# A change to a kernel

A Trainium2 kernel in raw Bass. Each change is traced through the code before it is run; then its result is given, and at the end why.

## The inputs

From the reference program:

~~~python
kernel_name = 'mk_seq_preln_d2_jaxref_r8_9810e1'
~~~

The reference program's inputs, by name, type and shape:

~~~text
L0_attn_x: float32 [1, 2048, 128]
L0_attn_wq: float32 [1024, 128]
L0_attn_wk: float32 [256, 128]
L0_attn_wv: float32 [256, 128]
L0_attn_wo: float32 [128, 1024]
L0_attn_q_norm_w: float32 [64]
L0_attn_k_norm_w: float32 [64]
L0_ffn_router_w: float32 [128, 16]
L0_ffn_router_b: float32 [16]
L0_ffn_w_gate: float32 [16, 128, 176]
L0_ffn_w_up: float32 [16, 128, 176]
L0_ffn_w_down: float32 [16, 176, 128]
L0_ffn_sw_gate: float32 [128, 176]
L0_ffn_sw_up: float32 [128, 176]
L0_ffn_sw_down: float32 [176, 128]
L1_attn_ln1_g: float32 [128]
L1_attn_ln1_b: float32 [128]
L1_attn_w_qkv: float32 [128, 384]
L1_attn_alpha_head: float32 [16]
L1_attn_w_out: float32 [128, 128]
L1_attn_ln2_g: float32 [128]
L1_attn_ln2_b: float32 [128]
L1_attn_w1: float32 [128, 1024]
L1_attn_b1: float32 [1024]
L1_attn_w2: float32 [1024, 128]
L1_attn_b2: float32 [128]
L1_attn_alpha: float32 []
L1_ffn_w_in: float32 [512, 128]
L1_ffn_w_out: float32 [128, 256]
L1_ffn_w1: float32 [512, 128]
L1_ffn_w2: float32 [8, 128, 256]
L1_ffn_wg: float32 [2, 128]
L1_ffn_we: float32 [8, 128]
L1_ffn_gb: float32 [2]
L1_ffn_eb: float32 [8]
~~~

## The kernel

This version passes the check below. Parts that the changes do not touch are left out, as marked.

~~~python
from contextlib import ExitStack
import numpy as np
import concourse.bass as bass
from concourse import mybir
F32 = mybir.dt.float32
BF16 = mybir.dt.bfloat16
I32 = mybir.dt.int32
ALU = mybir.AluOpType
ACT = mybir.ActivationFunctionType
AX_X = mybir.AxisListType.X
ds = bass.ds
P = 128
D = 128
T = 2048
NT = T // P
BLK = 512
NB = T // BLK
# ... lines 18 to 26 left out
H1, DK1, TOPK = 16, 8, 64
# ... lines 28 to 46 left out
def constants(nc, c, sem):
    ones_ready, picked = sem("const_ones"), sem("const_picked")
    with nc.Block() as block:
# ... lines 50 to 64 left out
        def _(pool):
            steps = [0]
            done = sem("const_step")
            def pick(t, pattern, base, mult, op, fill):
                if steps[0]:
                    pool.wait_ge(done, steps[0])
                pool.affine_select(out=t, in_=t, compare_op=op, fill=fill, base=base, pattern=pattern,
                                   channel_multiplier=mult).then_inc(done, 1)
                steps[0] += 1
            pool.wait_ge(ones_ready, 1)
            pick(c["ident"][:], [[-1, P]], 0, 1, ALU.is_equal, 0.0)
            pick(c["sel8"][:], [[-8, H1]], 0, 1, ALU.is_ge, 0.0)
            pick(c["sel8"][:], [[8, H1]], 7, -1, ALU.is_ge, 0.0)
            pick(c["strict"][:], [[1, P]], -1, -1, ALU.is_ge, 0.0)
            pick(c["halfdiag"][:, 0:64], [[0, 64]], 63, -1, ALU.is_ge, 0.0)
            pick(c["halfdiag"][:, 64:128], [[0, 64]], -64, 1, ALU.is_ge, 0.0)
            for k in range(2):
                v = c["sumsel"][:, k]
                pick(v[0:64], [[-1, 9]], -32 * k, 1, ALU.is_equal, 0.0)
                pick(v[64:128], [[-1, 9]], -32 * k, 1, ALU.is_equal, 0.0)
            for n in range(2):
                m = c["maskf"][:, n]
                pick(m, [[0, 2], [-1, SPAN]], WIN0, 1, ALU.is_ge, NEG)
                pick(m, [[0, 2], [1, SPAN]], -1, -1, ALU.is_ge, NEG)
            pick(c["maskf"][:, 0], [[0, 2], [1, SPAN]], -WIN0, 0, ALU.is_ge, NEG)
            pool.wait_ge(done, steps[0])
            pool.sem_inc(picked, 1)
def norm_tokens(nc, c, sem, tag, src, dst, dst_t, psum, gain=None, shift=None, load=None):
# ... lines 93 to 96 left out
    with ExitStack() as ctx:
# ... lines 98 to 109 left out
        def _(dve):
# ... lines 111 to 118 left out
            for i in range(NT):
                dve.tensor_scalar(dst[:, i], src[:, i], mv[:, i, 0:1], rstd[:, i:i + 1],
                                  ALU.subtract, ALU.mult).then_inc(normed, 1)
# ... lines 122 to 145 left out
def window_project(nc, c, sem, ap, w, hn_t, ps):
# ... lines 147 to 151 left out
    with ExitStack() as ctx:
# ... lines 153 to 161 left out
        def _(sp):
            sp.dma_start(wq[:], ap["wq"]).then_inc(loaded, 16)
            sp.dma_start(wkv[:], ap["wkv"]).then_inc(loaded, 16)
            for half in range(2):
                rows = slice(half * HD0, (half + 1) * HD0)
# ... lines 167 to 266 left out
def window_attend(nc, c, sem, ap, w, x, ps):
    UN = 8
# ... lines 269 to 273 left out
    with ExitStack() as ctx:
# ... lines 275 to 284 left out
        top = [sb(f"w_top{b}", [P, 2]) for b in range(2)]
# ... lines 286 to 313 left out
        def _(pe):
            def scores(k, u, b, early, first_tile):
                r = slice((u % 2) * HD0, (u % 2 + 1) * HD0)
# ... lines 317 to 367 left out
            def output(n, u):
                if u in (2, 4):
                    turn_y(n, u // 2 - 1)
                elif u == 6:
                    project(n, range(4))
                elif u == 7:
                    project(n, range(4, 8))
            def pair(t, first, last):
                for b in range(2):
                    n = 2 * t + b
                    for u in range(UN):
# ... lines 379 to 382 left out
                        elif not (last and b == 1):
# ... lines 384 to 391 left out
                        elif not at_start:
# ... lines 393 to 407 left out
        def _(dve):
# ... lines 409 to 414 left out
            def norm(n, b):
# ... lines 416 to 420 left out
                for g in range(2):
                    last = dve.tensor_tensor(y[:, 8 * g:8 * g + 8], ps_y[:, g].rearrange("p (h d) -> p h d", h=8),
                                             rden[:, 8 * g:8 * g + 8].unsqueeze(2).to_broadcast([P, 8, HD0]), ALU.mult)
# ... lines 424 to 428 left out
            def pair(t, first):
                for b in range(2):
                    n = 2 * t + b
                    for u in range(UN):
# ... lines 433 to 437 left out
                        dve.reduce_max(top[u % 2][:], ps_s[:, S_BANK[u], 0:2 * SPAN].rearrange("p (m s) -> p m s", m=2),
                                       AX_X).then_inc(m_ready, 1)
# ... lines 440 to 442 left out
                        dve.scalar_tensor_tensor(out=nbias[u % 2][:], in0=top[u % 2][:], scalar=-1.0,
# ... lines 444 to 495 left out
def route_top2(nc, c, sem, ap, hn_t, weight, ps):
# ... lines 497 to 499 left out
    with ExitStack() as ctx:
# ... lines 501 to 505 left out
        top8, total = sb("r_t8", [P, NT, 8]), sb("r_tot", [P, NT])
# ... lines 507 to 509 left out
        def _(sp):
            sp.dma_start(rw[:], ap["router_w"]).then_inc(loaded, 16)
            sp.dma_start(rb[:], ap["router_b"].to_broadcast([P, EN])).then_inc(loaded, 16)
        @block.tensor
        def _(pe):
# ... lines 515 to 521 left out
            for j in range(NT - 1):
                n = NT - 1 - j
                last = pe.matmul(ps[:, 1, (j + 1) * EN:NT * EN].rearrange("p (i e) -> p i e", e=EN), onesb[:],
                                 maskb[:, j:j + 1].to_broadcast([P, n, EN]), start=False, stop=(n == 1),
# ... lines 526 to 532 left out
        def _(dve):
# ... lines 534 to 538 left out
            def spread(t):
                return t.unsqueeze(2).to_broadcast([P, NT, EN])
# ... lines 541 to 543 left out
            then(dve.tensor_tensor(logit[:], ps[:, 0, 0:NT * EN].rearrange("p (i e) -> p i e", e=EN),
                                   rb[:].unsqueeze(1).to_broadcast([P, NT, EN]), ALU.add))
# ... lines 546 to 548 left out
            dve.tensor_tensor(maskb[:], logit[:], spread(top8[:, :, 1]), ALU.is_ge).then_inc(masked, 1)
            dve.tensor_tensor(prob[:], logit[:], spread(top8[:, :, 0]), ALU.subtract).then_inc(shifted, 1)
            dve.tensor_tensor(mask[:], logit[:], spread(top8[:, :, 1]), ALU.is_ge)
            dve.wait_ge(exped, 1)
            then(dve.reduce_sum(total[:], prob[:], AX_X))
            then(dve.reciprocal(total[:], total[:]))
            then(dve.tensor_tensor(prob[:], prob[:], spread(total[:]), ALU.mult))
            then(dve.tensor_tensor(picked[:], prob[:], mask[:], ALU.mult))
            then(dve.reduce_sum(pair_sum[:], picked[:], AX_X))
# ... lines 558 to 561 left out
            dve.scalar_tensor_tensor(out=weight[:, :, 0:EN], in0=ps[:, 1, 0:NT * EN].rearrange("p (i e) -> p i e", e=EN),
                                     scalar=float(CAP0), in1=picked[:], op0=ALU.is_lt, op1=ALU.mult)
            dve.memset(weight[:, :, EN:EN + 1], 1.0)
def experts0(nc, c, sem, ap, x, hn, hn_t, weight, ps):
# ... lines 566 to 568 left out
    with ExitStack() as ctx:
# ... lines 570 to 580 left out
        def _(sp):
            def load(n, b, e):
                def at(t):
                    return t[e] if isinstance(e, int) else t[ds(e, 1)].rearrange("a p f -> (a p) f")
                sp.dma_start(wgu[b][:], at(ap["w_gu"])).then_inc(loaded[b], 16)
                sp.dma_start(wd0[b][:], at(ap["w_d0"])).then_inc(loaded[b], 16)
                sp.dma_start(wd1[b][:], at(ap["w_d1"])).then_inc(loaded[b], 16)
# ... lines 588 to 597 left out
        def _(pe):
# ... lines 599 to 613 left out
            def expert(n, b, first, last):
                for j in range(NB):
# ... lines 616 to 620 left out
                    elif not last:
# ... lines 622 to 684 left out
def attention_inputs(nc, c, sem, ap, y_t, v_all, nt0, sd0, parts, ps):
# ... lines 686 to 691 left out
    with ExitStack() as ctx:
# ... lines 693 to 695 left out
        q_t, k_t, prod = sb("i_q", [P, T]), sb("i_k", [P, T]), sb("i_prod", [P, T])
# ... lines 697 to 701 left out
        qp = [sb(f"i_qp{n}", [P, T], BF16) for n in range(3)]
        kp = [sb(f"i_kp{n}", [P, T], BF16) for n in range(3)]
        q_res, k_res = sb("i_qres", [P, T]), sb("i_kres", [P, T])
# ... lines 705 to 728 left out
            pe.wait_ge(step, 1)
            for i in range(NT):
                last = pe.matmul(ps[:, 0, 0:D + 1], k_tok[:, i, 0:D], k_tok[:, i], start=(i == 0), stop=(i == NT - 1))
            last.then_inc(cov_ready, 1)
            pe.wait_ge(cov_taken, 1)
            for b in range(NB):
                pe.matmul(ps[:, 1 + b], cov[:], q_t[:, b * BLK:(b + 1) * BLK], start=True, stop=True).then_inc(turned, 1)
            for i in range(NT):
                pe.wait_ge(multiplied, i // TPB + 1)
                pe.matmul(ps[:, 5, i * H1:(i + 1) * H1], q_t[:, i * P:(i + 1) * P], k_sel[:], start=True, stop=True)
                last = pe.matmul(ps[:, 6, i * H1:(i + 1) * H1], prod[:, i * P:(i + 1) * P], c["sel8"][:],
                                 start=True, stop=True)
            last.then_inc(moment, 1)
        @block.scalar
        def _(act):
            for b in range(NB):
                act.wait_ge(projected, b + 1)
                act.mul(q_t[:, b * BLK:(b + 1) * BLK], ps[:, b], DK1 ** -0.5).then_inc(evacuated, 1)
            for b in range(NB):
                act.wait_ge(projected, NB + b + 1)
                act.copy(k_t[:, b * BLK:(b + 1) * BLK], ps[:, 4 + b]).then_inc(evacuated, 1)
            for i in range(NT):
                act.wait_ge(kv_ready, i + 1)
                act.copy(k_tok[:, i, 0:D], ps[:, i % 8, 0:D])
                act.copy(v_all[:, i], ps[:, i % 8, D:2 * D]).then_inc(kv_taken, 1)
            act.wait_ge(var_ready, 1)
            act.activation(sd0[:], var[:], ACT.Sqrt).then_inc(sd_ready, 1)
        @block.vector
        def _(dve):
            n = [0]
            def then(ins):
                n[0] += 1
                ins.then_inc(step, 1)
                dve.wait_ge(step, n[0])
            dve.memset(k_tok[:, :, D:D + 1], 1.0)
            then(dve.tensor_copy(block8[:].rearrange("p (h e) -> p h e", e=DK1),
                                 c["sel8"][:].unsqueeze(2).to_broadcast([P, H1, DK1])))
            dve.wait_ge(evacuated, NB)
            dve.tensor_copy(qp[0][:], q_t[:]).then_inc(q_split, 1)
            dve.wait_ge(q_split, 1)
            then(dve.tensor_tensor(q_res[:], q_t[:], qp[0][:], ALU.subtract))
            dve.tensor_copy(qp[1][:], q_res[:]).then_inc(q_split, 1)
            dve.wait_ge(q_split, 2)
            then(dve.tensor_tensor(q_res[:], q_res[:], qp[1][:], ALU.subtract))
            dve.tensor_copy(qp[2][:], q_res[:]).then_inc(q_split, 1)
            dve.wait_ge(cov_ready, 1)
            dve.scalar_tensor_tensor(out=cov[:], in0=ps[:, 0, 0:D], scalar=1.0 / T, in1=block8[:],
                                     op0=ALU.mult, op1=ALU.mult)
            dve.scalar_tensor_tensor(out=k_sel[:], in0=ps[:, 0, D:D + 1].to_broadcast([P, H1]), scalar=1.0 / T,
                                     in1=c["sel8"][:], op0=ALU.mult, op1=ALU.mult).then_inc(cov_taken, 1)
            for b in range(NB):
                dve.wait_ge(turned, b + 1)
                dve.tensor_tensor(prod[:, b * BLK:(b + 1) * BLK], ps[:, 1 + b], q_t[:, b * BLK:(b + 1) * BLK],
                                  ALU.mult).then_inc(multiplied, 1)
            dve.wait_ge(moment, 1)
            then(dve.tensor_copy(mean[:].rearrange("p (h i) -> p i h", h=H1),
                                 ps[:, 5, 0:NT * H1].rearrange("p (i h) -> p i h", h=H1)))
            then(dve.tensor_tensor(mu2[:], mean[:], mean[:], ALU.mult))
            then(dve.tensor_tensor(var[:].rearrange("p (h i) -> p i h", h=H1),
                                   ps[:, 6, 0:NT * H1].rearrange("p (i h) -> p i h", h=H1),
                                   mu2[:].rearrange("p (h i) -> p i h", h=H1), ALU.subtract))
            dve.tensor_scalar(var[:], var[:], 1e-30, None, ALU.max).then_inc(var_ready, 1)
            dve.wait_ge(sd_ready, 1)
            dve.scalar_tensor_tensor(out=nt0[:], in0=sd0[:], scalar=-Z0, in1=mean[:], op0=ALU.mult, op1=ALU.subtract)
        @block.gpsimd
        def _(pool):
            pool.wait_ge(evacuated, 2 * NB)
            pool.tensor_scalar(kp[0][:], k_t[:], 0.0, 1.0, ALU.add, ALU.mult).then_inc(k_split, 1)
            pool.wait_ge(k_split, 1)
            pool.tensor_tensor(k_res[:], k_t[:], kp[0][:], ALU.subtract).then_inc(ks, 1)
            pool.wait_ge(ks, 1)
            pool.tensor_scalar(kp[1][:], k_res[:], 0.0, 1.0, ALU.add, ALU.mult).then_inc(k_split, 1)
            pool.wait_ge(k_split, 2)
            pool.tensor_tensor(k_t[:], k_res[:], kp[1][:], ALU.subtract).then_inc(ks, 1)
# ... lines 803 to 810 stand in the diff
    set_up = sem("f_setup")
    s_filled, s_moved, near_filled, near_read = sem("f_sfilled"), sem("f_smoved"), sem("f_nfilled"), sem("f_nread")
    c0_done, t1_ready, c1_done = sem("f_c0"), sem("f_t1"), sem("f_c1")
    t2_ready, c2_done = sem("f_t2"), sem("f_c2")
    sorted_, bounded, settled, chain = sem("f_sorted"), sem("f_bound"), sem("f_settled"), sem("f_chain")
    with ExitStack() as ctx:
        def sb(name, shape, dt=F32):
            return ctx.enter_context(nc.sbuf_tensor(name, shape, dt))
        qs, ks = sb("f_q", [P, H1, T], BF16), sb("f_k", [P, H1, T], BF16)
        search = ctx.enter_context(ExitStack())
        def tb(name, shape, dt=F32):
            return search.enter_context(nc.sbuf_tensor(name, shape, dt))
        s = [tb(f"f_s{b}", [P, T]) for b in range(RING)]
        sign = [s[b][:].bitcast(BF16)[:, 0:T] for b in range(RING)]
        unused = [tb(f"f_unused{b}", [P, T], BF16) for b in range(2)]
        reject = tb("f_reject", [P, P], BF16)
        ones = tb("f_ones", [P, 1], BF16)
        cand = [tb(f"f_cand{b}", [P, 8 * LISTS]) for b in range(2)]
        ranks = tb("f_rank", [P, DEPTH])
        top = [tb(f"f_top{b}", [P, GROUP, DEPTH]) for b in range(KEPT)]
        bound = [tb(f"f_bound{b}", [P, GROUP]) for b in range(KEPT)]
        c0, c1, b1, gap = tb("f_c0s", [P, NT]), tb("f_c1s", [P, NT]), tb("f_b1s", [P, NT]), tb("f_gap", [P, NT])
# ... lines 833 to 839 stand in the diff
            for g in range(4):
                for n in range(TERMS):
                    sp.wait_ge(q_cleared, g + 1)
                    sp.wait_ge(k_cleared, g + 1)
                    rows = slice(n * DK1, (n + 1) * DK1)
                    hs = slice(4 * g, 4 * g + 4)
                    for st, part in ((qs, parts["q"][n // 3]), (ks, parts["k"][n % 3])):
                        src = part.rearrange("(h d) t -> d h t", d=DK1)
                        sp.dma_start(st[rows, hs], src[:, hs]).then_inc(loads[g], 16)
            for g in range(4):
                sp.wait_ge(loads[g], 32 * TERMS)
                hs = slice(4 * g, 4 * g + 4)
                sp.dma_start(stacks["q"][hs].rearrange("h r t -> r h t"), qs[0:KROWS, hs]).then_inc(imaged, 16)
                sp.dma_start(stacks["k"][hs].rearrange("h r t -> r h t"), ks[0:KROWS, hs]).then_inc(imaged, 16)
            sp.wait_ge(imaged, 128)
        @block.tensor
        def _(pe):
            def score(bank, h, i, j, alone):
                return pe.matmul(ps[:, bank + j], qs[:, ds(h, 1), i * P:(i + 1) * P].rearrange("p a q -> p (a q)"),
                                 ks[:, ds(h, 1), j * BLK:(j + 1) * BLK].rearrange("p a q -> p (a q)"),
                                 start=alone, stop=True, skip_group_check=not alone)
            def fill_scores(h, i, first):
                if not first:
                    pe.wait_ge(s_moved, NT * h + i)
                for j in range(NB):
                    last = score(0, h, i, j, True)
                last.then_inc(s_filled, 1)
            def fill_near(h, i, first):
                t = NT * h + i
                for j in range(NB):
                    if not first:
                        pe.wait_ge(near_read, LISTS * t - LISTS + 2 * j + 2)
                    pe.matmul(ps[:, NB + j], reject[:], ones[:].to_broadcast([P, BLK]), start=True, stop=False,
                              skip_group_check=True)
                pe.wait_ge(c2_done, t + 1)
                for j in range(NB):
                    pe.matmul(ps[:, NB + j], reject[:], sign[i % RING][:, j * BLK:(j + 1) * BLK], start=False, stop=False,
                              skip_group_check=True)
                for j in range(NB):
                    score(NB, h, i, j, False).then_inc(near_filled, 1)
            def run(h, first=False, last=False):
                for i in range(NT):
                    if i >= 3:
                        fill_near(h, i - 3, first and i == 3)
                    elif not first:
                        fill_near(h - 1, NT + i - 3, False)
                    if i + 1 < NT:
                        fill_scores(h, i + 1, False)
                    elif not last:
                        fill_scores(h + 1, 0, False)
            pe.wait_ge(set_up, 1)
            pe.wait_ge(loads[0], 32 * TERMS)
            fill_scores(0, 0, True)
            run(0, first=True)
            with pe.Fori(1, 3) as h:
                run(h)
            for g in range(1, 4):
                pe.wait_ge(loads[g], 32 * TERMS)
            with pe.Fori(3, H1 - 1) as h:
                run(h)
            run(H1 - 1, last=True)
            for i in range(NT - 3, NT):
                fill_near(H1 - 1, i, False)
        @block.scalar
        def _(act):
            def count0(h, i, first):
                t = NT * h + i
                act.wait_ge(s_moved, t + 1)
                if not first:
                    act.wait_ge(c0_done, t)
                act.activation(unused[0][:], s[i % RING][:], ACT.Sign, bias=nt0[:, ds(t, 1)],
                               accum_out=c0[:, i:i + 1]).then_inc(c0_done, 1)
            def count1(h, i, first):
                t = NT * h + i
                act.wait_ge(t1_ready, t + 1)
                if not first:
                    act.wait_ge(c1_done, t)
                act.activation(unused[1][:], s[i % RING][:], ACT.Sign, bias=b1[:, i:i + 1],
                               accum_out=c1[:, i:i + 1]).then_inc(c1_done, 1)
            def count2(h, i):
                t = NT * h + i
                act.wait_ge(t2_ready, t + 1)
                act.activation(sign[i % RING], s[i % RING][:], ACT.Sign, bias=nt0[:, ds(t, 1)],
                               accum_out=c2[:, ds(t, 1)]).then_inc(c2_done, 1)
            def run(h, first):
                for i in range(NT):
                    if i >= 3:
                        count2(h, i - 3)
                    elif not first:
                        count2(h - 1, NT + i - 3)
                    if i >= 1:
                        count1(h, i - 1, first and i == 1)
                    elif not first:
                        count1(h - 1, NT - 1, False)
                    count0(h, i, first and i == 0)
            run(0, True)
            with act.Fori(1, H1) as h:
                run(h, False)
            count2(H1 - 1, NT - 3)
            count1(H1 - 1, NT - 1, False)
            count2(H1 - 1, NT - 2)
            count2(H1 - 1, NT - 1)
        @block.vector
        def _(dve):
            for g in range(4):
                dve.memset(qs[64:P, 4 * g:4 * g + 4].rearrange("p h t -> p (h t)").bitcast(F32), 0.0).then_inc(q_cleared, 1)
            for j in range(DEPTH):
                dve.memset(ranks[:, j:j + 1], float(j))
            dve.memset(ones[:], 1.0)
            dve.memset(minus1[:], -1.0)
            dve.tensor_scalar(reject[:], c["identb"][:], -REJECT, None, ALU.mult).then_inc(set_up, 1)
            def move(t):
                dve.wait_ge(s_filled, t + 1)
                if t >= RING:
                    dve.wait_ge(near_filled, NB * (t - RING + 1))
                dve.tensor_scalar(s[t % RING][:], ps[:, 0:NB].rearrange("p a k -> p (a k)"), 1.0, None, ALU.mult, ALU.max,
                                  accum_out=mx_all[:, t:t + 1]).then_inc(s_moved, 1)
            def largest(t, n):
                if n == 0 and t >= 2:
                    dve.wait_ge(sorted_, 3 * (t - 1))
                if n % 2 == 0:
                    dve.wait_ge(near_filled, NB * t + n // 2 + 1)
                dve.max(cand[t % 2][:, 8 * n:8 * n + 8],
                        ps[:, NB + n // 2, (n % 2) * PART:(n % 2 + 1) * PART]).then_inc(near_read, 1)
# ... lines 964 to 970 stand in the diff
                g = t // GROUP
                if r:
                    dve.wait_ge(sorted_, 3 * t + 2)
                dve.max(top[g % KEPT][:, t % GROUP, 8 * r:8 * r + 8], cand[t % 2][:]).then_inc(sorted_, 1)
            def drop(t):
# ... lines 976 to 996 stand in the diff
                pool.memset(ks[64:P, 4 * g:4 * g + 4].rearrange("p h t -> p (h t)").bitcast(F32), 0.0).then_inc(k_cleared, 1)
            pool.wait_ge(k_cleared, 4)
            pool.wait_ge(set_up, 1)
            count = [0]
            def do(ins):
                ins.then_inc(chain, 1)
                count[0] += 1
                pool.wait_ge(chain, count[0])
            def tt(out, a, b, op):
# ... lines 1006 to 1016 stand in the diff
                two(gap[:, i:i + 1], u[:], -0.25 / AIM, sd0[:, t:t + 1], ALU.add, ALU.mult)
# ... lines 1018 to 1024 stand in the diff
                two(inv[:], den[:], den[:], 0.004, ALU.mult, ALU.add)
                tt(inv[:], inv[:], minus1[:], ALU.pow)
                two(inv[:], inv[:], den[:], gap[:, i:i + 1], ALU.mult, ALU.mult)
                two(cross[:], c0[:, i:i + 1], -WANT, over[:], ALU.add, ALU.mult)
                two(inv[:], sd0[:, t:t + 1], SLOPE, inv[:], ALU.mult, ALU.add)
# ... lines 1030 to 1076 stand in the diff
    far_ready, summed, flagged, numbered, scored, chosen, step = (sem("far_" + n) for n in (
        "found", "summed", "flagged", "numbered", "scored", "chosen", "step"))
    tiles = H1 * NT
    rounds = TOPK // 8
    with ExitStack() as ctx:
        def sb(name, shape, dt=F32):
            return ctx.enter_context(nc.sbuf_tensor("far_" + name, shape, dt))
        far, ones = sb("rows", [P, tiles]), sb("ones", [P, 1])
        number, left = sb("number", [1, tiles]), sb("left", [1, tiles])
        last8, total = sb("last8", [1, 8]), sb("total", [1, 1])
        how_many, tile, head = sb("how_many", [1, 1], I32), sb("tile", [1, 1], I32), sb("head", [1, 1], I32)
        top8 = [sb(f"top{r}", [P, 8]) for r in range(rounds + 1)]
        mid, work = sb("mid", [P, 1]), sb("work", [P, T])
        block = ctx.enter_context(nc.Block())
        @block.gpsimd
        def _(pool):
            pool.iota(number[:], [[1, tiles]], base=1, channel_multiplier=0,
                      allow_small_or_imprecise_dtypes=True).then_inc(numbered, 1)
        @block.tensor
        def _(pe):
            pe.wait_ge(far_ready, 1)
            pe.matmul(ps[0:1, 0, 0:tiles], ones[:], far[:], start=True, stop=True).then_inc(summed, 1)
            pe.wait_ge(flagged, 1)
            n = pe.value_load(how_many[0:1, 0:1], min_val=0, max_val=tiles)
            with pe.Fori(0, n):
                pe.wait_ge(chosen, 1)
                pe.sem_clear(chosen)
                t = pe.value_load(tile[0:1, 0:1], min_val=0, max_val=tiles - 1)
                h = pe.value_load(head[0:1, 0:1], min_val=0, max_val=H1 - 1)
                for j in range(4):
                    last = pe.matmul(ps[:, 4 + j], qs[:].rearrange("p h t -> p (h t)")[:, ds(t * P, P)],
                                     ks[:, ds(h, 1), j * BLK:(j + 1) * BLK].rearrange("p a q -> p (a q)"),
                                     start=True, stop=True)
                last.then_inc(scored, 1)
        @block.vector
        def _(dve):
            steps = [0]
            def then(ins):
                steps[0] += 1
                ins.then_inc(step, 1)
                dve.wait_ge(step, steps[0])
            dve.memset(ones[:], 1.0)
            dve.tensor_scalar(far[:], flags[:], 0.5, None, ALU.is_gt).then_inc(far_ready, 1)
            dve.wait_ge(numbered, 1)
            dve.wait_ge(summed, 1)
            then(dve.tensor_scalar(left[:], ps[0:1, 0, 0:tiles], 0.0, None, ALU.is_gt))
            then(dve.reduce_sum(total[:], left[:], AX_X))
            then(dve.tensor_tensor(left[:], left[:], number[:], ALU.mult))
            dve.tensor_copy(how_many[:], total[:]).then_inc(flagged, 1)
            dve.wait_ge(flagged, 1)
            n = dve.value_load(how_many[0:1, 0:1], min_val=0, max_val=tiles)
            with dve.Fori(0, n):
                dve.sem_clear(step)
                steps[0] = 0
                then(dve.max(last8[:], left[:]))
                then(dve.tensor_scalar(total[:], last8[:, 0:1], 1.0 / NT, -0.5 / NT - 0.5, ALU.mult, ALU.add))
                dve.tensor_copy(head[:], total[:])
                dve.tensor_scalar(tile[:], last8[:, 0:1], -1.0, None, ALU.add).then_inc(chosen, 1)
                then(dve.scalar_tensor_tensor(out=left[:], in0=left[:], scalar=last8[:, 0:1], in1=left[:],
                                              op0=ALU.is_lt, op1=ALU.mult))
                dve.wait_ge(scored, 1)
                dve.sem_clear(scored)
                t = dve.value_load(tile[0:1, 0:1], min_val=0, max_val=tiles - 1)
                then(dve.tensor_copy(work[:], ps[:, 4:8].rearrange("p a s -> p (a s)")))
                for r in range(rounds):
                    then(dve.max(top8[r][:], work[:]))
                    then(dve.match_replace(work[:], top8[r][:], work[:], NEG))
                then(dve.max(top8[rounds][:], work[:]))
                then(dve.tensor_tensor(mid[:], top8[rounds - 1][:, 7:8], top8[rounds][:, 0:1], ALU.add))
                then(dve.tensor_scalar(thr[:, ds(t, 1)], mid[:], 0.5, None, ALU.mult))
def shift_rows(nc, c, sem, thr, mx_all, shifts, ps):
    step, turned, taken, split, stored = sem("s_step"), sem("s_turn"), sem("s_taken"), sem("s_split"), sem("s_stored")
    with ExitStack() as ctx:
        def sb(name, shape, dt=F32):
            return ctx.enter_context(nc.sbuf_tensor(name, shape, dt))
# ... lines 1152 to 1155 left out
        def _(dve):
            dve.tensor_tensor(thr[:], thr[:], mx_all[:], ALU.min).then_inc(step, 1)
# ... lines 1158 to 1160 left out
            dve.tensor_tensor(res[:], neg[:], part[0][:], ALU.subtract).then_inc(step, 1)
# ... lines 1162 to 1164 left out
            dve.tensor_tensor(neg[:], res[:], part[1][:], ALU.subtract).then_inc(step, 1)
# ... lines 1166 to 1168 left out
        def _(pe):
            pe.wait_ge(step, 1)
            for n, src in enumerate((mx_all, thr)):
# ... lines 1172 to 1187 left out
def blend_heads(nc, c, sem, ap, stacks, shifts, v_all, o_all, ps):
    UN, QB = NT, NB
    BATCH, PER_GROUP, KEPT = 4, UN // 4, 8
# ... lines 1191 to 1196 left out
    with ExitStack() as ctx:
        def sb(name, shape, dt=F32):
            return ctx.enter_context(nc.sbuf_tensor(name, shape, dt))
        k_m = [sb(f"b_km{b}", [P, T], BF16) for b in range(2)]
        k_th = [sb(f"b_kt{b}", [P, T], BF16) for b in range(2)]
        q = [sb(f"b_q{b}", [P, T], BF16) for b in range(2)]
        v9 = [sb(f"b_v9{b}", [P, NT, 32]) for b in range(2)]
        e = [sb(f"b_e{b}", [P, BLK]) for b in range(KEPT)]
        em = [sb(f"b_em{b}", [P, BLK]) for b in range(KEPT)]
# ... lines 1206 to 1211 left out
        def _(sp):
            sp.dma_start(gate_raw[:], ap["alpha_head"].to_broadcast([P, H1])).then_inc(gate_in, 16)
            sp.wait_ge(zeroed, 6)
            def load(h, b):
                def at(t):
                    return t[h] if isinstance(h, int) else t[ds(h, 1)].rearrange("a r t -> (a r) t")
                sp.dma_start(k_m[b][0:KROWS], at(stacks["k"])).then_inc(loaded[b], 16)
                sp.dma_start(q[b][0:KROWS], at(stacks["q"])).then_inc(loaded[b], 16)
# ... lines 1220 to 1222 left out
                sp.dma_start(k_th[b][0:KROWS], at(stacks["k"])).then_inc(loaded[b], 16)
# ... lines 1224 to 1242 left out
        def _(pe):
# ... lines 1244 to 1260 left out
            def weigh(k, b, j):
                pe.wait_ge(exp_done, k + BATCH)
                for c in range(BATCH):
# ... lines 1264 to 1267 left out
                    pe.matmul(ps[g:g + 32, 6], v9[b][:, n], e[n % KEPT][:], start=at_first, stop=at_last)
                    last = pe.matmul(ps[g + 32:g + 64, 6], v9[b][:, n], em[n % KEPT][:], start=at_first, stop=at_last)
# ... lines 1270 to 1277 left out
            def group(h, qb, b, early, b_prev):
                g = QB * h + qb
                for p in range(PER_GROUP):
# ... lines 1281 to 1288 left out
                    elif not early:
# ... lines 1290 to 1308 left out
        def _(act):
# ... lines 1310 to 1316 left out
            def group(g, early):
                for j in range(UN):
                    k = UN * g + j
                    act.wait_ge(m_ready, k + 1)
                    if j % BATCH == 0 and not (early and j < KEPT):
                        act.wait_ge(pv_done, PER_GROUP * g + (j - KEPT) // BATCH + 1)
                    act.activation(e[j % KEPT][:], ps[:, M_BANK[j % BATCH]], ACT.Exp).then_inc(exp_done, 1)
# ... lines 1324 to 1330 left out
        def _(dve):
# ... lines 1332 to 1351 left out
            def finish(h, n):
# ... lines 1353 to 1356 left out
                elif n == 1:
                    dve.wait_ge(fin, base + 1)
                    dve.tensor_tensor(rden[:], rden[:], gate[:, ds(h, 1)].to_broadcast([P, NT, 2]), ALU.mult).then_inc(fin, 1)
                elif n == 2:
                    dve.wait_ge(fin, base + 2)
                    for s in range(2):
                        last = dve.tensor_tensor(part[s][:], od[:, :, s, 0:DK1],
                                                 rden[:, :, s].unsqueeze(2).to_broadcast([P, NT, DK1]), ALU.mult)
# ... lines 1365 to 1368 left out
            def group(h, qb, early, head_start):
                g = QB * h + qb
                for j in range(UN):
# ... lines 1372 to 1374 left out
                    if j % BATCH == 0 and not (early and j < KEPT):
                        dve.wait_ge(pv_done, PER_GROUP * g + (j - KEPT) // BATCH + 1)
                    dve.scalar_tensor_tensor(out=em[j % KEPT][:], in0=ps[:, T_BANK[j % BATCH]], scalar=0.0, in1=e[j % KEPT][:],
                                             op0=ALU.is_ge, op1=ALU.mult).then_inc(mask_done, 1)
# ... lines 1379 to 1392 left out
def project_heads(nc, c, sem, ap, o_all, y, ps):
    loaded, turned, taken, made = sem("j_loaded"), sem("j_turned"), sem("j_taken"), sem("j_made")
    with ExitStack() as ctx:
        def sb(name, shape, dt=F32):
            return ctx.enter_context(nc.sbuf_tensor(name, shape, dt))
        w, alpha, o_t = sb("j_w", [P, D]), sb("j_alpha", [P, 1]), sb("j_ot", [P, T])
        block = ctx.enter_context(nc.Block())
        @block.sync
        def _(sp):
            sp.dma_start(w[:], ap["w_out"]).then_inc(loaded, 16)
            sp.dma_start(alpha[:], ap["alpha"].to_broadcast([P, 1])).then_inc(loaded, 16)
# ... lines 1404 to 1428 left out
def mlp1(nc, c, sem, ap, x, y, z_t, ps):
    CH = HID1 // P
    loaded, up, hid, down, read, step = sem("m_loaded"), sem("m_up"), sem("m_hid"), sem("m_down"), sem("m_read"), sem("m_step")
    with ExitStack() as ctx:
# ... lines 1433 to 1439 left out
        def _(sp):
            for out, in_ in ((w1, ap["w1"]), (b1, ap["b1"]), (w2, ap["w2"])):
                sp.dma_start(out[:], in_).then_inc(loaded, 16)
            sp.dma_start(b2[:], ap["b2"].to_broadcast([P, D])).then_inc(loaded, 16)
            sp.dma_start(alpha[:], ap["alpha"].to_broadcast([P, 1])).then_inc(loaded, 16)
# ... lines 1445 to 1479 left out
        def _(dve):
# ... lines 1481 to 1484 left out
            dve.tensor_tensor(x[:], x[:], b2[:].unsqueeze(1).to_broadcast([P, NT, D]), ALU.add).then_inc(step, 1)
# ... lines 1486 to 1491 left out
def route_groups(nc, c, sem, ap, xn_t, weight, ps):
    EN = G1 + E1
    loaded, scored, step, shifted, exped = sem("g_loaded"), sem("g_scored"), sem("g_step"), sem("g_shift"), sem("g_exp")
    with ExitStack() as ctx:
# ... lines 1496 to 1502 left out
        total, mask = sb("g_total", [P, NT]), sb("g_mask", [P, NT, E1])
        block = ctx.enter_context(nc.Block())
        @block.sync
        def _(sp):
            sp.dma_start(rw[:], ap["w_route"]).then_inc(loaded, 16)
            sp.dma_start(rb[:], ap["b_route"].to_broadcast([P, EN])).then_inc(loaded, 16)
# ... lines 1509 to 1519 left out
        def _(dve):
# ... lines 1521 to 1525 left out
            def spread(t, m):
                return t.unsqueeze(2).to_broadcast([P, NT, m])
            dve.wait_ge(loaded, 32)
            dve.wait_ge(scored, 1)
            then(dve.tensor_tensor(logit[:], ps[:, 0, 0:NT * EN].rearrange("p (i e) -> p i e", e=EN),
                                   rb[:].unsqueeze(1).to_broadcast([P, NT, EN]), ALU.add))
            g0, g1 = logit[:, :, 0], logit[:, :, 1]
            then(dve.tensor_tensor(high[:], g0, g1, ALU.max))
            then(dve.tensor_tensor(first[:, :, 0], g0, g1, ALU.is_lt))
            then(dve.tensor_tensor(first[:, :, 1], g0, g1, ALU.is_ge))
            for g in range(G1):
                o = slice(4 * g, 4 * g + 4)
# ... lines 1538 to 1543 left out
            dve.tensor_tensor(ex[:, :, 0:G1], logit[:, :, 0:G1], spread(high[:], G1), ALU.subtract)
            dve.tensor_tensor(ex[:, :, G1:EN], masked[:], spread(top8[:, :, 0], E1), ALU.subtract).then_inc(shifted, 1)
            dve.tensor_tensor(mask[:], masked[:], spread(top8[:, :, 1], E1), ALU.is_ge)
            dve.wait_ge(exped, 1)
            dve.reduce_sum(total[:], ex[:, :, 0:G1], AX_X)
            then(dve.reduce_sum(low[:], ex[:, :, G1:EN], AX_X))
            then(dve.tensor_tensor(total[:], total[:], low[:], ALU.mult))
            then(dve.reciprocal(total[:], total[:]))
            then(dve.tensor_tensor(mask[:], mask[:], ex[:, :, G1:EN], ALU.mult))
            dve.tensor_tensor(weight[:], mask[:], spread(total[:], E1), ALU.mult)
def experts1(nc, c, sem, ap, x, xn_t, weight, ps):
# ... lines 1555 to 1557 left out
    with ExitStack() as ctx:
# ... lines 1559 to 1571 left out
        def _(pe):
# ... lines 1573 to 1583 left out
            def downs(b):
                pe.wait_ge(hid, 4 * (b + 1))
                for i in range(TPB):
                    n = TPB * b + i
                    ts = slice(i * P, (i + 1) * P)
# ... lines 1589 to 1646 left out
def program(nc, ap, out):
    with ExitStack() as ctx:
# ... lines 1649 to 1662 left out
        with ExitStack() as layer:
            hn = layer.enter_context(nc.sbuf_tensor("hn", [P, NT, D], F32))
            hn_t = layer.enter_context(nc.sbuf_tensor("hn_t", [P, T], F32))
            load_tokens(nc, sem, x, ap["x"])
            norm_tokens(nc, c, sem, "n0", x, hn, hn_t, ps)
            with ExitStack() as att:
                w = {n: att.enter_context(nc.sbuf_tensor("w_all_" + n, s, F32)) for n, s in (
                    ("q", [P, 8, T]), ("k", [P, 2, WIN0 + T]), ("v", [P, NT, 256]), ("v_old", [WIN0, NT + 1, 256]),
# ... lines 1671 to 1680 left out
def layer1(nc, c, sem, ap, x, ps):
    parts = {n: nc.dram_tensor("parts_" + n, [3, P, T], BF16).ap() for n in "qk"}
    stacks = {n: nc.dram_tensor("stacks_" + n, [H1, KROWS, T], BF16).ap() for n in "qk"}
    with ExitStack() as layer:
# ... lines 1685 to 1688 left out
        nt0, sd0 = sb("nt0", [P, H1 * NT]), sb("sd0", [P, H1 * NT])
        thr, mx_all = sb("thr", [P, H1 * NT]), sb("mx_all", [P, H1 * NT])
        with ExitStack() as prep:
            yn = prep.enter_context(nc.sbuf_tensor("yn", [P, NT, D], F32))
            yn_t = prep.enter_context(nc.sbuf_tensor("yn_t", [P, T], F32))
# ... lines 1694 to 1697 left out
            attention_inputs(nc, c, sem, ap, yn_t, v_all, nt0, sd0, parts, ps)
        find_thresholds(nc, c, sem, parts, stacks, nt0, sd0, thr, mx_all, ps)
        shifts = nc.dram_tensor("shifts", [2, 3, H1 * NT, P], BF16).ap()
        shift_rows(nc, c, sem, thr, mx_all, shifts, ps)
        o_all, z_t = sb("o_all", [P, NT, D]), sb("z_t", [P, T])
# ... lines 1703 to 1726 left out
def layouts(inputs):
    a = {k: np.asarray(v) for k, v in inputs.items()}
    L = {}
    L["x"] = a["L0_attn_x"].reshape(T, D)
    order = [4 * (2 * (ch // 4) + half) + ch % 4 for ch in range(8) for half in range(2)]
    wq = a["L0_attn_wq"].reshape(H0, HD0, D)[order].reshape(H0 * HD0, D)
    L["wq"] = wq.T
    L["wkv"] = np.concatenate([a["L0_attn_wk"], a["L0_attn_wv"]]).T
# ... lines 1735 to 1750 left out
    L["w1"], L["b1"] = a["L1_attn_w1"], a["L1_attn_b1"].reshape(HID1 // P, P).T
    L["w2"] = a["L1_attn_w2"].reshape(HID1 // P, P, D).transpose(1, 0, 2)
    L["b2"] = a["L1_attn_b2"].reshape(1, D)
    L["w_route"] = np.concatenate([a["L1_ffn_wg"], a["L1_ffn_we"]]).T
    L["b_route"] = np.concatenate([a["L1_ffn_gb"], a["L1_ffn_eb"]]).reshape(1, G1 + E1)
    L["w_in"] = np.stack([a["L1_ffn_w_in"].T, a["L1_ffn_w1"].T], axis=1)
    L["w_o"] = a["L1_ffn_w_out"].T.reshape(HF1 // P, P, D).transpose(1, 0, 2)
    L["w_e"] = a["L1_ffn_w2"].transpose(2, 0, 1).reshape(HF1 // P, P, E1 * D).transpose(1, 0, 2)
    return {k: np.ascontiguousarray(v) for k, v in L.items()}
def kernel(**inputs):
# ... lines 1761 to 1766 left out
    out = nc.dram_tensor("out_x", (T, D), F32, kind="ExternalOutput").ap()
    program(nc, ap, out)
    r = run_bass_kernel_spmd(nc, [{"in_" + k: v for k, v in arrays.items()}], core_ids=[0])
    return r.results[0]["out_x"].reshape(1, T, D)
~~~

## The check

Each version is built for the chip and then run in the instruction-level simulator with its race detector on. The run must end, and the outputs must be finite and agree with the reference within bounds. A version can fail by a data race, a semaphore race, a deadlock, NaN or inf, wrong values, a read of memory that it has not written, or a refusal by the build. The simulator fills memory that was never written with NaN and refuses most reads of bytes that still belong to an earlier tile. The race detector takes semaphore waits and drains, with what follows from them, as order. Queue order serves between TensorE's matmuls and transposes, except in the row-tile case below; on another engine it does not order a compute instruction's write after an earlier compute instruction's read, whatever the distance. It also counts as data races, when nothing orders them, two engines on one PSUM bank and 32-partition quadrant, reads included; two matmuls from different row tiles of one tiling mode into one bank and quadrant; and two Pool instructions in which different Q7 cores both read or both write the same 16 partitions, the cores being counted from each operand's start partition. A wait on an engine's compute instruction covers its earlier compute instructions. Most reads of SBUF or PSUM bytes last written under another tensor's name are refused, padding included.

## Change 1, to the kernel above

~~~diff
--- before.py
+++ after.py
@@ -803,8 +803,9 @@
             pool.wait_ge(ks, 2)
             pool.tensor_scalar(kp[2][:], k_t[:], 0.0, 1.0, ALU.add, ALU.mult).then_inc(k_split, 1)
 def find_thresholds(nc, c, sem, parts, stacks, nt0, sd0, thr, mx_all, ps):
-    RING, GROUP, KEPT, LISTS, DEPTH = 4, 8, 3, 8, 16
+    RING, GROUP, KEPT, LISTS, DEPTH = 4, 8, 2, 8, 16
     PART = T // LISTS
+    STEPS = 14
     WANT = 2.0 * AIM - T
     loads = [sem(f"f_load{g}") for g in range(4)]
     q_cleared, k_cleared, imaged = sem("f_qcleared"), sem("f_kcleared"), sem("f_imaged")
@@ -833,7 +834,7 @@
         c2 = tb("f_c2s", [P, H1 * NT])
         hot, pick = tb("f_hot", [P, GROUP, DEPTH]), tb("f_pick", [P, GROUP, DEPTH])
         minus1, u, over, den, inv, cross = (tb(f"f_{n}", [P, 1]) for n in ("minus1", "u", "over", "den", "inv", "cross"))
-        depth, sure = tb("f_depth", [P, GROUP]), tb("f_sure", [P, GROUP])
+        depth, sure, at, above, edge = (tb(f"f_{n}", [P, GROUP]) for n in ("depth", "sure", "at", "above", "edge"))
         block = search.enter_context(nc.Block())
         @block.sync
         def _(sp):
@@ -964,7 +965,7 @@
             def limit(t):
                 g = t // GROUP
                 if t % GROUP == 0 and g >= KEPT:
-                    dve.wait_ge(settled, g - KEPT + 1)
+                    dve.wait_ge(settled, STEPS * (g - KEPT + 1))
                 dve.wait_ge(near_read, LISTS * t + LISTS)
                 dve.reduce_max(bound[g % KEPT][:, t % GROUP:t % GROUP + 1], cand[t % 2][:, 7::8], AX_X).then_inc(bounded, 1)
             def rank(t, r):
@@ -976,21 +977,71 @@
                 dve.wait_ge(sorted_, 3 * t + 1)
                 dve.wait_ge(bounded, t + 1)
                 dve.match_replace(cand[t % 2][:], top[t // GROUP % KEPT][:, t % GROUP, 0:8], cand[t % 2][:], NEG).then_inc(sorted_, 1)
+            def settle(g, n):
+                gs, e, b = slice(GROUP * g, GROUP * g + GROUP), top[g % KEPT], STEPS * g
+                if n == 0:
+                    dve.wait_ge(settled, b)
+                    op = dve.tensor_scalar(depth[:], c2[:, gs], -0.5, float(TOPK) - T / 2, ALU.mult, ALU.add)
+                elif n == 1:
+                    dve.wait_ge(settled, b + 1)
+                    op = dve.tensor_tensor(hot[:], ranks[:].unsqueeze(1).to_broadcast([P, GROUP, DEPTH]),
+                                           depth[:].unsqueeze(2).to_broadcast([P, GROUP, DEPTH]), ALU.is_equal)
+                elif n == 2:
+                    dve.wait_ge(settled, b + 2)
+                    dve.wait_ge(sorted_, 3 * GROUP * (g + 1))
+                    op = dve.tensor_tensor(pick[:], e[:], hot[:], ALU.mult)
+                elif n == 3:
+                    op = dve.tensor_tensor(edge[:], hot[:, :, 0], nt0[:, gs], ALU.mult)
+                elif n == 4:
+                    dve.wait_ge(settled, b + 3)
+                    op = dve.reduce_sum(at[:], pick[:], AX_X)
+                elif n == 5:
+                    op = dve.reduce_sum(sure[:], hot[:], AX_X)
+                elif n == 6:
+                    dve.wait_ge(settled, b + 5)
+                    op = dve.tensor_tensor(pick[:, :, 1:DEPTH], e[:, :, 0:DEPTH - 1], hot[:, :, 1:DEPTH], ALU.mult)
+                elif n == 7:
+                    dve.wait_ge(bounded, GROUP * (g + 1))
+                    op = dve.tensor_tensor(depth[:], at[:], bound[g % KEPT][:], ALU.is_ge)
+                elif n == 8:
+                    dve.wait_ge(settled, b + 7)
+                    op = dve.reduce_sum(above[:], pick[:, :, 1:DEPTH], AX_X)
+                elif n == 9:
+                    dve.wait_ge(settled, b + 8)
+                    op = dve.tensor_tensor(sure[:], sure[:], depth[:], ALU.mult)
+                elif n == 10:
+                    dve.wait_ge(settled, b + 9)
+                    op = dve.tensor_tensor(above[:], above[:], edge[:], ALU.subtract)
+                elif n == 11:
+                    dve.wait_ge(settled, b + 10)
+                    op = dve.tensor_scalar(sd0[:, gs], sure[:], -1.0, 1.0, ALU.mult, ALU.add)
+                elif n == 12:
+                    dve.wait_ge(settled, b + 11)
+                    op = dve.tensor_tensor(above[:], above[:], at[:], ALU.add)
+                else:
+                    dve.wait_ge(settled, b + 13)
+                    op = dve.tensor_scalar(thr[:, gs], above[:], 0.5, None, ALU.mult)
+                op.then_inc(settled, 1)
             move(0)
-            for t in range(H1 * NT + 4):
+            for t in range(H1 * NT + GROUP + 4):
                 near, done = t - 3, t - 4
-                if done >= 0:
+                g, n = (t - GROUP - 4) // GROUP, 2 * ((t - GROUP - 4) % GROUP)
+                if t + 1 < H1 * NT:
+                    move(t + 1)
+                if 0 <= done < H1 * NT:
                     limit(done)
                     rank(done, 0)
-                for n in range(LISTS):
+                for j in range(LISTS):
                     if 0 <= near < H1 * NT:
-                        largest(near, n)
-                    if n == 2 and done >= 0:
+                        largest(near, j)
+                    if j == 1 and g >= 0 and n < STEPS:
+                        settle(g, n)
+                    if j == 2 and 0 <= done < H1 * NT:
                         drop(done)
-                if t + 1 < H1 * NT:
-                    move(t + 1)
-                if done >= 0:
-                    rank(done, 1)
+                    if j == 5 and g >= 0 and n < STEPS:
+                        settle(g, n + 1)
+                    if j == 6 and 0 <= done < H1 * NT:
+                        rank(done, 1)
         @block.gpsimd
         def _(pool):
             for g in range(4):
@@ -1006,11 +1057,10 @@
                 do(pool.tensor_tensor(out, a, b, op))
             def two(out, a, x, y, f, g):
                 do(pool.tensor_scalar(out, a, x, y, f, g))
-            def total(t):
-                for n in (8, 4, 2, 1):
-                    tt(t[:, :, 0:n], t[:, :, 0:n], t[:, :, n:2 * n], ALU.add)
             def step1(t):
                 i = t % NT
+                if t >= 2:
+                    pool.wait_ge(t2_ready, t - 1)
                 pool.wait_ge(c0_done, t + 1)
                 two(u[:], c0[:, i:i + 1], T + 2.0 * AIM, 1.0, ALU.add, ALU.mult)
                 tt(u[:], u[:], minus1[:], ALU.pow)
@@ -1018,7 +1068,9 @@
                 pool.tensor_tensor(b1[:, i:i + 1], nt0[:, t:t + 1], gap[:, i:i + 1], ALU.add).then_inc(t1_ready, 1)
             def step2(t):
                 i = t % NT
-                pool.wait_ge(t1_ready, t + 1)
+                pool.wait_ge(t1_ready, min(t + 2, H1 * NT))
+                if t:
+                    pool.wait_ge(t2_ready, t)
                 pool.wait_ge(c1_done, t + 1)
                 two(over[:], c1[:, i:i + 1], -WANT, 1.0, ALU.add, ALU.mult)
                 tt(den[:], c0[:, i:i + 1], c1[:, i:i + 1], ALU.subtract)
@@ -1030,47 +1082,15 @@
                 two(cross[:], cross[:], 0.0, inv[:], ALU.is_lt, ALU.mult)
                 two(inv[:], sd0[:, t:t + 1], -SLOPE, cross[:], ALU.mult, ALU.add)
                 pool.tensor_scalar(nt0[:, t:t + 1], inv[:], over[:], b1[:, i:i + 1], ALU.mult, ALU.add).then_inc(t2_ready, 1)
-            def settle(g, n):
-                gs, e = slice(GROUP * g, GROUP * g + GROUP), top[g % KEPT]
-                if n == 0:
-                    pool.wait_ge(sorted_, 3 * GROUP * (g + 1))
-                    pool.wait_ge(bounded, GROUP * (g + 1))
-                    two(depth[:], c2[:, gs], -0.5, float(TOPK) - T / 2, ALU.mult, ALU.add)
-                    tt(hot[:], ranks[:].unsqueeze(1).to_broadcast([P, GROUP, DEPTH]),
-                       depth[:].unsqueeze(2).to_broadcast([P, GROUP, DEPTH]), ALU.subtract)
-                elif n == 1:
-                    tt(hot[:], hot[:], hot[:], ALU.mult)
-                    two(hot[:], hot[:], 0.06, 1.0, ALU.is_lt, ALU.mult)
-                elif n == 2:
-                    tt(pick[:, :, 1:DEPTH], e[:, :, 0:DEPTH - 1], e[:, :, 1:DEPTH], ALU.add)
-                    two(pick[:, :, 0], nt0[:, gs], -2.0, 0.0, ALU.mult, ALU.add)
-                    tt(pick[:], pick[:], hot[:], ALU.mult)
-                elif n == 3:
-                    total(pick)
-                elif n == 4:
-                    two(thr[:, gs], pick[:, :, 0], 0.5, 0.0, ALU.mult, ALU.add)
-                    tt(pick[:], e[:], hot[:], ALU.mult)
-                elif n == 5:
-                    total(pick)
-                elif n == 6:
-                    total(hot)
-                else:
-                    tt(sure[:], pick[:, :, 0], bound[g % KEPT][:], ALU.subtract)
-                    two(sure[:], sure[:], 0.0, 1.0, ALU.is_ge, ALU.mult)
-                    tt(sure[:], sure[:], hot[:, :, 0], ALU.mult)
-                    two(sd0[:, gs], sure[:], -1.0, 1.0, ALU.mult, ALU.add)
-                    pool.sem_inc(settled, 1)
             two(sd0[:], sd0[:], 4.0 * AIM * STEP, 0.0, ALU.mult, ALU.add)
-            for t in range(H1 * NT + GROUP + 5):
+            for t in range(H1 * NT + 1):
                 if t % NT == 0:
                     pool.sem_clear(chain)
                     count[0] = 0
-                if 1 <= t <= H1 * NT:
-                    step2(t - 1)
                 if t < H1 * NT:
                     step1(t)
-                if t >= GROUP + 5:
-                    settle((t - GROUP - 5) // GROUP, (t - GROUP - 5) % GROUP)
+                if t:
+                    step2(t - 1)
         search.close()
         rank_far_rows(nc, c, sem, qs, ks, sd0, thr, ps)
 def rank_far_rows(nc, c, sem, qs, ks, flags, thr, ps):
~~~

### Trace

1. Hunks in order.
   - `find_thresholds` head: `KEPT` 3→2, `STEPS = 14` added.
   - Tiles: `at`, `above`, `edge`, each `[P, GROUP]`, join `depth`, `sure`.
   - `limit`: waits `settled` for `STEPS * (g - KEPT + 1)`.
   - DVE: a 14-step `settle(g, n)`. The loop runs to `H1*NT+GROUP+4`, `move(t + 1)` goes first, `rank(done, 1)` goes to j==6.
   - Pool: `total` and `settle` removed, waits on `t2_ready` added, the `t1_ready` wait raised to `min(t + 2, H1 * NT)`, `step1(t)` now before `step2(t - 1)`.

2. Tile count. H1*NT = 256, so t runs 0..267. `g, n = (t - 12)//8, 2*((t - 12)%8)`. At t=11, g=-1 and settle is skipped. At t=12, g=0, n=0, giving steps 0 and 1. At t=18, n=12, giving 12 and 13. At t=19, n=14 is not below 14. The last group is g=31, t=260..266. Each group makes exactly 14 increments, so group g starts from b=14g. The counts close.

3. Could the smaller ring overwrite `top` or `bound` early? Group g+2 reuses the slot at done=8g+16, t=8g+20. `limit` there waits `STEPS * (g + 1)`. Step 13 of group g was issued at t=8g+18, earlier on the same queue, so the wait is reachable. It covers reads of `e` at steps 2 and 6 and of `bound` at step 7. `rank(done, 0)` follows that wait. Closed, with no cycle.

4. Settle's own hazards; the Trainium skill's Vector engine page says program order does not make a same-engine read-after-write safe, and the check does not let it order a write after an earlier read either, so every edge needs a covering wait or an explicit drain.
   - 0: writes `depth` after `settled` b, so all of the previous group is done; this clears all scratch tiles for rewriting.
   - 1: reads `depth` after b+1. 2: reads `hot` after b+2, and `e` after `sorted_` 3*8*(g+1).
   - 3: writes `edge` from `hot`, already covered.
   - 4: reads `pick` after b+3. 5: writes `sure` from `hot`.
   - 6: rewrites `pick[1:]` after b+5, so step 4's read has ended.
   - 7: rewrites `depth`, whose reader, step 1, is done by b+5; `at` from step 4 is also done; `bound` follows `bounded`.
   - 8: reads `pick` after b+7. 9: `sure` and the new `depth` after b+8.
   - 10: `above` from step 8 after b+9. 11: `sure` after b+10. 12: `above` after b+11. 13: after b+13.
   All increments come from DVE in its order, so no count has two possible sources.

5. Does `settle` read Pool- and ACT-written data without the old Pool waits? Step 0 reads `c2[:, gs]`, step 3 `nt0[:, gs]`, and step 11 overwrites `sd0[:, gs]`. At t=8g+12, near is 8g+9, past the group's last tile 8g+7. `largest` has waited `near_filled` for that later tile; PE's near scores follow `pe.wait_ge(c2_done, t + 1)`, and `count2` follows `t2_ready`. The final `step2` instruction comes after its `sd0` reads and the waits on their chain increments. For g=31, t=260, near 255 was waited at t=258. All three are ordered transitively, and Pool later touches only other columns.

6. `ranks` used to be guarded by Pool's wait on `set_up`; DVE now reads its own memsets with no direct wait. `reject`, issued after the memsets, increments `set_up`; PE waits it before the first `s_filled`, and `move(0)` waits `s_filled`. The path back to DVE exists, so the read at step 1 is ordered. `at`, `above`, `edge` and every element of `pick` are written before being read, under their own names.

7. Moving `move(t + 1)` forward: could it deadlock? At t it needs `s_filled` t+2 and, from t=3, `near_filled` 4(t-2). PE issues `fill_near(t-3)` before `fill_scores(t+1)`. The former waits `near_read` up to 8(t-3), supplied by `largest(t-4)` in the preceding trip, and `c2_done` t-2. ACT's `count2(t-3)` needs `t2_ready` t-2 and comes after `count0(t-1)`, whose `s_moved` t was issued a trip earlier. Pool's `step2(t-3)` follows `step1(t-2)`, needing `c0_done` t-1, and needs `c1_done` t-2, hence `t1_ready` t-2. Everything lies behind `move(t)`, not `move(t + 1)`. At t=3, tile 0's near fill has no `near_read` wait. At t=254, `move(255)` needs tile 251's near, likewise free. The slot overwritten is tile t-3's, whose last reader PE is covered by that `near_filled`.

8. `rank(done, 1)` at j==6: `drop` at j==2 supplies `sorted_` 3*done+2. `largest(near, 0)` waits 3*(near-1), met by the preceding trip's rank. `near` and `done` have opposite parity, so `cand` does not clash. At t=259 near is 256 and only the done work runs; t=260 onward skips it by `done < H1 * NT`.

9. Pool order. `step1(t)` waits `t2_ready` t-1, from `step2(t-2)`, already issued. `step2(t-1)` waits `t1_ready` min(t+1, 256): given by `step1(t)`, and 256 at the final t=256. It also waits `t2_ready` t-1, protecting `over`, `inv` and `b1`, read by the preceding unchained instruction. `u` is protected by the chain wait on `gap`'s write; `gap`, `b1` and `c0` columns repeat after 16 tiles. `chain` is cleared at t%16==0 after every chained increment has been waited on, even with step1 now first; step2 then continues from the reset count.

10. Values. With `c2` = 2*count-2048, `depth` = 64-count, exact; `is_equal` agrees with the old 0.06 test at integers and half integers. For depth d≥1, `thr` = (e[d-1]+e[d])/2 as before. For d=0 the old result was -nt0; the new one is (e[0]-nt0)/2, midway between the Sign cut and the largest remaining score, still separating the same 64. Flags remain 1-sure with the same bound comparison, exact because `at` sums one value and zeros.

11. Legality: all settle operands are fp32 SBUF from partition 0, with matching [P,8] or [P,8,16] shapes, two tensor inputs at most. The three 32-byte additions per partition are smaller than the removed `top` slot.

12. Forecast: the riskiest new access is step 11's overwrite of `sd0` on DVE against Pool's reads; it closes through `pe.wait_ge(c2_done, t + 1)` and `largest`'s `near_filled` wait. No fault remains in the printed lines, so a pass is expected.

Verdict before the run: it passes the check (chance of passing: 88 in 100).

### Result

The version passed the check. It also gave the right result on a Trainium2 chip.

## Why change 1 passed

A near version failed with a data race:

~~~text
RaceCondition: Single-core race (core 0)
WRITE(f_over) without proper synchronization with prior op READ(f_over) which is Pool instruction #3673, but this WRITE is only synchronized with Pool instructions through #3672.
Prior Instruction I-21910 :  PL TensorScalarPtr wait:S[f_chain]>=192 out=[dt.float32@nt0_set+254:[[256, 128], [1, 1]]] in=[dt.float32@f_inv_set:[[1, 128], [1, 1]], dt.float32@f_over_set:[[1, 128], [1, 1]], dt.float32@f_b1s_set+14:[[16, 128], [1, 1]]] op0=AluOpType.mult reverse0=False op1=AluOpType.add reverse1=False apply_transpose=False is_tensor_scalar_addr=False is_scalar_tensor_tensor=False is_tensor_tensor_scan=False negate_second_output=False  update:S[f_t2]++1
[cut]
~~~

From that version to this one:

~~~diff
--- before.py
+++ after.py
@@ -1070,4 +1070,6 @@
                 i = t % NT
                 pool.wait_ge(t1_ready, min(t + 2, H1 * NT))
+                if t:
+                    pool.wait_ge(t2_ready, t)
                 pool.wait_ge(c1_done, t + 1)
                 two(over[:], c1[:, i:i + 1], -WANT, 1.0, ALU.add, ALU.mult)
~~~

The tightest place is the last `step2`. Each `step2` ends in an unchained `pool.tensor_scalar(nt0...)` that reads `over` and increments only `t2_ready`; the next `step2` opens by writing `over`. The check's rule decides: Pool queue order does not order a write after an earlier read.

In the earlier kernel `step1(255)` came after `step2(254)`, so `step2(255)`'s wait for `t1_ready` 256 also covered that read. Here `step1(t)` runs before `step2(t - 1)`, so `t1_ready` 256 precedes the read. For t from 2 to 255, `step1(t)` waits `t2_ready` t-1, covering the previous `step2`. At t=256 no `step1` runs. `c1_done` 256 does not help: ACT issues `count1(H1 - 1, NT - 1, False)` before `count2(H1 - 1, NT - 2)`, which is the one that needs `t2_ready` 255.

Only `if t: pool.wait_ge(t2_ready, t)` remains, asking for 255. The near version lacks these two lines. Its message names the pair's reader: output `nt0_set+254`, input `f_b1s_set+14` (254 % 16), read of `f_over` as #3673, synchronized only through #3672. `f_chain>=192` is 16 trips of 12 chained steps. The write is likely `step2(255)`'s first. Whether the near version errs on a chip was not run.

The trace in hindsight. The forecast was right. Step 9 decided it: it quotes the `t2_ready` t-1 wait as protecting `over`, though it does not see that only the last trip depends on it.

Step 7 has two false statements. "`s_moved` t was issued a trip earlier": `move(t-1)` gives `s_moved` t, issued in trip t-2, two trips earlier. "At t=254, `move(255)` needs tile 251's near, likewise free": `fill_near` for tile 251 waits `near_read` up to 2008, supplied by `largest(250)` in trip 253. Neither changes the conclusion. Step 11 is also inexact: `settle` steps 6 and 8 work on `[P,8,15]` slices, not `[P,8]` or `[P,8,16]`; their shapes still match.

The pass settles in the simulator the doubts over deadlock, the `sd0` overwrite and the `top` ring.

To carry over. When two steps of a software pipeline on Pool swap order, recheck which semaphore covers each unchained final read, and run the last trip, where one of the two steps no longer runs and its waits vanish with it.
